# A change to a kernel

A Trainium2 kernel in raw Bass. Each change is traced through the code before it is run; then its result is given, and at the end why.

## The inputs

From the reference program:

~~~python
kernel_name = 'mk_xattn_seq_d2_seqx_r4_ddf4c1'
~~~

The reference program's inputs, by name, type and shape:

~~~text
x: float32 [4, 512, 256]
ctx_768: float32 [4, 1601, 192]
L0_xattn_Wq1: float32 [256, 1024]
L0_xattn_Wk1: float32 [256, 1024]
L0_xattn_Wv1: float32 [256, 1024]
L0_xattn_Wo1: float32 [1024, 256]
L0_xattn_bo1: float32 [256]
L0_xattn_Wq2: float32 [256, 1024]
L0_xattn_Wk2: float32 [192, 1024]
L0_xattn_Wv2: float32 [192, 1024]
L0_xattn_Wo2: float32 [1024, 256]
L0_xattn_bo2: float32 [256]
L0_xattn_Wp: float32 [256, 2048]
L0_xattn_bp: float32 [2048]
L0_xattn_Wf: float32 [1024, 256]
L0_xattn_bf: float32 [256]
L0_xattn_g1: float32 [256]
L0_xattn_b1: float32 [256]
L0_xattn_g2: float32 [256]
L0_xattn_b2: float32 [256]
L0_xattn_g3: float32 [256]
L0_xattn_b3: float32 [256]
L1_xattn_sq_w: float32 [256, 256]
L1_xattn_sk_w: float32 [256, 256]
L1_xattn_sv_w: float32 [256, 256]
L1_xattn_so_w: float32 [256, 256]
L1_xattn_so_b: float32 [256]
L1_xattn_cq_w: float32 [256, 256]
L1_xattn_ck_w: float32 [192, 256]
L1_xattn_cv_w: float32 [192, 256]
L1_xattn_co_w: float32 [256, 256]
L1_xattn_co_b: float32 [256]
L1_xattn_n1_g: float32 [256]
L1_xattn_n1_b: float32 [256]
L1_xattn_n2_g: float32 [256]
L1_xattn_n2_b: float32 [256]
L1_xattn_n3_g: float32 [256]
L1_xattn_n3_b: float32 [256]
L1_xattn_n4_g: float32 [256]
L1_xattn_n4_b: float32 [256]
L1_xattn_f1_w1: float32 [256, 1024]
L1_xattn_f1_b1: float32 [1024]
L1_xattn_f1_w2: float32 [1024, 256]
L1_xattn_f1_b2: float32 [256]
L1_xattn_f2_w1: float32 [256, 1024]
L1_xattn_f2_b1: float32 [1024]
L1_xattn_f2_w2: float32 [1024, 256]
L1_xattn_f2_b2: float32 [256]
~~~

## The kernel

This version passes the check below. Parts that the changes do not touch are left out, as marked.

~~~python
from contextlib import ExitStack
import concourse.bass as bass
from concourse import mybir
F32 = mybir.dt.float32
F32R = mybir.dt.float32r
ALU = mybir.AluOpType
ACT = mybir.ActivationFunctionType
AX = mybir.AxisListType
P = 128
B = 4
NQ = 512
DIM = 256
KT = DIM // P
# ... lines 14 to 22 left out
BANK = 512
class Attention:
    def __init__(self, name, layer, keys, cross):
        self.name, self.layer, self.keys, self.cross = name, layer, keys, cross
# ... lines 27 to 31 left out
        self.NG = B * self.groups_b
        self.kp = keys + keys % 2
        self.NC = -(-keys // P)
        self.NCP = -(-self.NC // 2)
        self.U = self.NCP * self.G
        self.scale = self.dh ** -0.5
        self.NB = -(-keys // BANK)
        self.blk = keys if self.NB == 1 else 402
        self.block_at = [0] if self.NB == 1 else [0, 400, 800, keys - 402]
        self.rows = self.inner // self.groups_b
# ... lines 42 to 45 left out
SELF0 = Attention("self0", 0, NQ, False)
CROSS0 = Attention("cross0", 0, SC, True)
SELF1 = Attention("self1", 1, NQ, False)
# ... lines 49 to 62 left out
class Program:
    def __init__(self, nc, ins, out, keep):
# ... lines 65 to 68 left out
        self.x = dram("x_scratch", [B, P, KT, NQ], F32)
        self.q, self.k, self.v, self.o = {}, {}, {}, {}
        for a in (SELF0, CROSS0, SELF1, CROSS1):
            self.q[a.name] = [dram(f"q_{p}_{a.name}", [a.NG, a.rows, NQ], F32) for p in ("hi", "lo")]
            self.k[a.name] = [dram(f"k_{p}_{a.name}", [a.NG, a.rows, a.kp], F32) for p in ("hi", "lo")]
            self.v[a.name] = dram(f"v_{a.name}", [a.NG, P, a.NC, P], F32)
            self.o[a.name] = [dram(f"o_{p}_{a.name}", [a.NG, P, NQ], F32) for p in ("hi", "lo")]
        self.maxima = [dram(f"maxima{n}", [32, P], F32) for n in range(2)]
        self.inverse = [dram(f"inverse{n}", [32, P], F32) for n in range(2)]
        self.vec = self.sbuf("vectors", [P, NVEC], F32)
        self.ones = self.sbuf("ones", [P, P], F32)
# ... lines 80 to 82 left out
    def sbuf(self, name, shape, dt):
        return self.keep.enter_context(self.nc.sbuf_tensor(name, shape, dt))
    def sem(self, name):
        handle = self.phase_sems.enter_context(self.nc.semaphore(name))
        self.handles.append(handle)
        return handle
# ... lines 89 to 96 left out
        at = VEC_AT[name] + t
        return self.vec[:, at:at + 1]
def setup_phase(pr):
# ... lines 100 to 102 left out
    with ExitStack() as st:
# ... lines 104 to 109 left out
        def _(pool):
            nc.gpsimd.memset(pr.ones[:], 1.0)
# ... lines 112 to 120 left out
def project_phase(pr, name, after=None, ff=None, attn=None, x_in=None, x_out=None):
# ... lines 122 to 126 left out
    cross = a is not None and a.cross
    qt = a.inner // P if attn else 0
    kcols = ([(0, NQ)] if not cross else [(0, 402), (402, 400), (802, 400), (1202, 400)]) if attn else []
    vhalf = a.inner // min(a.inner, BANK) if attn else 0
    vw = a.inner // vhalf if attn else 0
    NV = a.NC if attn else 0
    AHEAD = {("mean", 0), ("var", 0), ("scale", 0), ("shift", 0), ("after", 0), ("after", 1), ("residual", 0)}
    prologue = [("after", 0), ("after", 1), ("residual", 0)] * bool(after)
    prologue += [("mean", 0), ("var", 0), ("scale", 0), ("shift", 0)]
    qs = [("q", m) for m in range(qt)]
    ks = [("k", m) for m in range(qt * len(kcols))]
    vs = [("v", ch) for ch in range(NV)]
    kvs = sorted(ks + vs, key=lambda step: (step[1] + 0.5) / len(ks if step[0] == "k" else vs))
# ... lines 140 to 151 stand in the diff
        order = ([("swap_x", 0)] + qs[:4] + [("context", 0)] + qs[4:] + [("after", 0), ("after", 1),
                 ("residual", 0)] + kvs[:2] + [("mean", 0)] + kvs[2:5] + [("var", 0)] + kvs[5:8] + [("scale", 0)]
                 + kvs[8:10] + [("shift", 0)] + kvs[10:])
    elif attn:
        order = ([("swap_x", 0)] + qs[:4] + [("mean", 0)] + qs[4:6] + [("var", 0)] + qs[6:] + kvs[:5]
                 + [("scale", 0)] + kvs[5:] + [("shift", 0)])
    else:
        order = gates + [("after", 0)] + outs + [("swap_x", 0), ("after", 1), ("residual", 0), ("mean", 0),
                                                 ("var", 0), ("scale", 0), ("shift", 0)]
    last_order = [s for s in order if s not in AHEAD]
    def d_tiles(kind):
        return {"mean": 1, "var": 1, "q": 1, "k": 1, "out": 1, "gate": int(geglu)}.get(kind, 0)
# ... lines 164 to 166 left out
    ND, NA = sum(d_tiles(k) for k, _ in order), sum(a_tiles(k) for k, _ in order)
    GR = 2 if geglu else 3
    NAB = 2 if after else 4
    NSPLIT = qt * (1 + len(kcols))
    SPL = 4
    VPL = 4 if cross and ff else 2
    uses = [len(range(s, NSPLIT, SPL)) for s in range(SPL)]
    v_uses = [len(range(s, NV, VPL)) for s in range(VPL)]
    split_no = {step: n for n, step in enumerate(s for s in order if s[0] in "qk")}
# ... lines 176 to 179 left out
    def sem(what):
        return pr.sem(f"{name}_{what}")
# ... lines 182 to 187 left out
    HALVES = [slice(0, NQ // 2), slice(NQ // 2, NQ)]
    centred = sem("centred")
    squared, inverted, rooted, scaled = sem("squared"), sem("inverted"), sem("rooted"), sem("scaled")
# ... lines 191 to 195 left out
    with ExitStack() as st:
        def sb(what, shape, dt=F32):
            return st.enter_context(nc.sbuf_tensor(f"{name}_{what}", shape, dt))
# ... lines 199 to 203 left out
        if after:
            ko = after[0].groups_b
            wo = weight(after[1], P, ko, DIM)
# ... lines 207 to 213 left out
        x = sb("x", [P, KT, NQ])
        x_from = sb("x_from", [P, KT, NQ]) if after else x
        xc, sq = sb("xc", [P, KT, NQ]), sb("sq", [P, KT, NQ])
        ud = sq if ff and attn else sb("ud", [P, KT, NQ])
        var, dev = sb("var", [P, NQ]), sb("dev", [P, NQ])
        z = [[sb(f"z{ln}_{h}", [P, KT, NQ], F32R) for h in ("hi", "lo")] for ln in range(n_ln)]
        ln_vectors = [x_[1:3] for x_ in (ff, attn) if x_]
        if after:
            o = [sb(f"o_{h}", [P, ko, NQ], F32R) for h in ("hi", "lo")]
        if ff:
            u = [sb(f"u_{h}", [P, FT, NQ], F32R) for h in ("hi", "lo")]
            gate = sb("gate", [P, GR, NQ])
            uf = sb("uf", [P, 2, NQ]) if geglu else gate
        if attn:
            sp_hi, sp_lo = sb("split_hi", [P, SPL, NQ], F32R), sb("split_lo", [P, SPL, NQ], F32R)
            v_sb = sb("v_sb", [P, VPL, a.groups_b * P])
            if cross:
                ctx_raw = sb("ctx_raw", [P, 2, SCP])
                c = [sb(f"c_{h}", [P, 2, SCP], F32R) for h in ("hi", "lo")]
        ps = st.enter_context(nc.psum_tensor(f"{name}_ps", [P, 8, BANK], F32))
        pieces, split_by = [], {}
        for which, hi, lo, p, t, n in weights:
            src = pr.ins[which].rearrange("(t p) n -> p t n", p=p)
            for_context = cross and which in attn[4:6]
# ... lines 238 to 257 left out
        def product3(out, w, wsl, y, ysl, kts):
            n = 0
            for kt in range(kts):
                for wi, yi in ((0, 0), (0, 1), (1, 0)):
                    last = nc.tensor.matmul(out, w[wi][(slice(None), kt) + wsl], y[yi][(slice(None), kt) + ysl],
                                            start=(n == 0), stop=(n == 3 * kts - 1))
                    n += 1
            return last
        def product5(out, x_, xsl, y, ysl):
# ... lines 267 to 270 left out
            for n, (p_, r_) in enumerate(pairs):
                last = nc.tensor.matmul(out, p_[:, xsl], r_[:, ysl], start=(n == 0), stop=(n == 4))
            return last
# ... lines 274 to 279 left out
        def _(sp):
            def load_x(b):
                sp.dma_start(x_from[:], x_in[bass.ds(b, 1)].rearrange("b p t n -> (b p) t n")).then_inc(x_loaded, 16)
            def load_o(b):
                for h in range(2):
                    sp.dma_start(words(o[h][:]), pr.o[after[0].name][h][bass.ds(b * ko, ko)]
# ... lines 286 to 298 left out
            def element(b, steps, more):
                d = ac = 0
                if after and more:
                    sp.wait_ge(r_read, KT * (b + 1))
                    load_x(b + 1)
                for kind, m in steps:
                    if kind == "swap_x":
# ... lines 306 to 312 left out
                    elif (kind, m) == ("after", 1) and more > 1:
                        sp.wait_ge(r_tile, KT * (b + 2))
                        load_o(b + 2)
                    elif kind == "context":
# ... lines 317 to 319 left out
                    elif kind == "q":
                        store_split(b, (kind, m), d, pr.q[a.name], m, 0, NQ)
# ... lines 322 to 335 left out
            for i, piece in enumerate(pieces):
# ... lines 337 to 339 left out
                if after and i + 1 == min(NR, split_by[after[1]]):
                    load_o(0)
            if cross:
                load_context(0)
            if after:
                sp.wait_ge(r_tile, KT)
                load_o(1)
            with sp.Fori(0, B - 2, 1) as b:
                element(b, order, 2)
            element(B - 2, order, 1)
# ... lines 350 to 367 left out
        def _(pe):
            def element(b, steps):
# ... lines 370 to 378 left out
                def statistic(src):
                    out = d_bank()
                    for kt in range(KT):
                        last = nc.tensor.matmul(out, pr.mean_ones[:], src[:, kt, :],
                                                start=(kt == 0), stop=(kt == KT - 1))
                    last.then_inc(d_tile, 1)
                for kind, m in steps:
                    of = nxt if m == 0 else b
                    if kind == "after":
                        if m == 0:
                            pe.wait_ge(w_split, split_by[after[1]])
# ... lines 390 to 394 left out
                    elif kind == "mean":
                        if m:
                            pe.wait_ge(d_read, 1 + d_count(b, d))
                        elif after:
# ... lines 399 to 402 left out
                    elif kind == "var":
# ... lines 404 to 419 left out
                    elif kind in ("q", "k", "v"):
                        pe.wait_ge(w_split, len(pieces))
                        if kind == "q" or not cross:
# ... lines 423 to 429 left out
                        elif kind == "k":
                            t, c0, w = k_place(m)
                            rows, cols, out = slice(t * P, (t + 1) * P), slice(c0, c0 + w), d_bank()[:, 0:w]
                            if cross:
                                last = product5(out, wk, rows, c, cols)
                            else:
                                last = product3(out, wk, (rows,), src, (cols,), KT)
                            last.then_inc(d_tile, 1)
                        else:
                            r = a.chunk_rows(m)
                            for hf in range(vhalf):
                                rows, cols = slice(m * P, m * P + r), slice(hf * vw, (hf + 1) * vw)
                                out = a_bank()[0:r, 0:vw]
                                if cross:
                                    last = product5(out, c, rows, wv, cols)
                                else:
                                    last = product3(out, src, (rows,), wv, (cols,), KT)
                                last.then_inc(a_tile, 1)
# ... lines 448 to 452 left out
            with pe.Fori(0, B - 1, 1) as b:
                element(b, order)
            element(B - 1, last_order)
        @block.scalar
        def _(act):
            def element(b, steps):
# ... lines 459 to 466 left out
                for kind, m in steps:
                    of = nxt if m == 0 else b
                    if kind == "mean":
# ... lines 470 to 472 left out
                    elif kind == "scale":
                        for n, half in enumerate(HALVES):
                            act.wait_ge(inverted, 2 * ln_no(m, of) + n + 1)
                            nc.scalar.activation(dev[:, half], var[:, half], ACT.Sqrt).then_inc(rooted, 1)
                    elif kind == "shift":
# ... lines 478 to 480 left out
                        for n, half in enumerate(HALVES):
                            act.wait_ge(scaled, 2 * ln_no(m, of) + n + 1)
                            for kt in range(KT):
                                last = nc.scalar.activation(z[m][0][:, kt, half], ud[:, kt, half], ACT.Identity,
                                                            bias=pr.vcol(ln_vectors[m][1], kt))
                            last.then_inc(z_hi_done, 1)
# ... lines 487 to 498 left out
                    elif kind == "context":
                        act.wait_ge(ctx_loaded, 16 * (b + 1))
                        nc.scalar.copy(c[0][:], ctx_raw[:]).then_inc(ctx_hi_done, 1)
                    elif kind in ("q", "k"):
                        n, w = split_no[kind, m], NQ if kind == "q" else k_place(m)[2]
# ... lines 504 to 528 left out
            with act.Fori(0, B - 1, 1) as b:
                element(b, order)
            element(B - 1, last_order)
        @block.vector
        def _(dve):
            def element(b, steps):
# ... lines 535 to 543 left out
                for kind, m in steps:
                    of = nxt if m == 0 else b
                    if kind == "residual":
# ... lines 547 to 549 left out
                        for t in range(KT):
                            dve.wait_ge(r_tile, KT * nxt + t + 1)
                            nc.vector.scalar_tensor_tensor(out=x[:, t, :], in0=ps[:, 6 + t, :],
                                                           scalar=pr.vcol(after[2], t), in1=x_from[:, t, :],
                                                           op0=ALU.add, op1=ALU.add).then_inc(r_read, 1)
                    elif kind == "mean":
                        mean = tile_here()
                        for half in HALVES:
                            for kt in range(KT):
                                last = nc.vector.tensor_tensor(xc[:, kt, half], x[:, kt, half], mean[:, half],
                                                               ALU.subtract)
                            last.then_inc(centred, 1)
                        dve.wait_ge(centred, 2 * ln_no(m, of) + 2)
                        dve.sem_inc(d_read, 1)
                    elif kind == "var":
                        nc.vector.tensor_scalar(var[:], tile_here(), EPS, None, ALU.add).then_inc(d_read, 1)
                        dve.wait_ge(d_read, 1 + d_count(b, d) + 1)
                        for half in HALVES:
                            nc.vector.reciprocal(var[:, half], var[:, half]).then_inc(inverted, 1)
                    elif kind == "scale":
                        for n, half in enumerate(HALVES):
                            dve.wait_ge(rooted, 2 * ln_no(m, of) + n + 1)
                            for kt in range(KT):
                                last = nc.vector.scalar_tensor_tensor(
                                    out=ud[:, kt, half], in0=xc[:, kt, half],
                                    scalar=pr.vcol(ln_vectors[m][0], kt), in1=dev[:, half],
                                    op0=ALU.mult, op1=ALU.mult)
                            last.then_inc(scaled, 1)
                    elif kind == "shift":
                        for n, half in enumerate(HALVES):
                            dve.wait_ge(z_hi_done, 2 * ln_no(m, of) + n + 1)
                            for kt in range(KT):
                                last = nc.vector.scalar_tensor_tensor(
                                    out=z[m][1][:, kt, half], in0=ud[:, kt, half],
                                    scalar=pr.vcol(ln_vectors[m][1], kt), in1=z[m][0][:, kt, half].bitcast(F32),
                                    op0=ALU.add, op1=ALU.subtract)
                        last.then_inc(z_done, 1)
                    elif kind == "gate":
                        if geglu:
# ... lines 589 to 591 left out
                            nc.vector.scalar_tensor_tensor(
                                out=uf[:, m % GR, :], in0=t, scalar=pr.vcol(ff[4], m), in1=gate[:, m % GR, :],
                                op0=ALU.add, op1=ALU.mult).then_inc(d_read, 1)
# ... lines 595 to 598 left out
                    elif kind == "context":
# ... lines 600 to 602 left out
                    elif kind == "out":
                        nc.vector.scalar_tensor_tensor(out=x[:, m, :], in0=tile_here(), scalar=pr.vcol(ff[6], m),
                                                       in1=x[:, m, :], op0=ALU.add, op1=ALU.add)\
                            .then_inc(d_read, 1)
                    elif kind in ("q", "k"):
                        n, w = split_no[kind, m], NQ if kind == "q" else k_place(m)[2]
# ... lines 609 to 626 left out
            with dve.Fori(0, B - 1, 1) as b:
                element(b, order)
            element(B - 1, last_order)
def attend_narrow(pr, name, a):
    nc = pr.nc
    pr.start_phase()
    NC, KP, S, NB, NG = a.NC, a.kp, a.keys, a.NB, a.NG
    SLOTS = 3 if a.cross else 4
# ... lines 635 to 638 left out
    MXB, SCB = 4, 3
    LEAD = 4 if a.cross else 5
    OS = 3
    T = NG * NC
    HALF = NQ // 2
    LAST = a.chunk_rows(NC - 1)
    NV = 1 + (LAST < P)
    BACK = 1 if a.cross else 2
    INVERT_AT = NC + 4 if a.cross else 2 * NC
    HIGH_AT = NC + 10 if a.cross else 3 * NC
    def pairs_by(tau):
        return min(NG * PAIRS, -(-PAIRS * (NC + LEAD + tau + 1) // NC))
    def sem(what):
        return pr.sem(f"{name}_{what}")
    loaded = [sem(f"loaded{s}") for s in range(SLOTS)]
    v_loaded = [sem(f"v_loaded{s}") for s in range(SLOTS)]
    fill_set, minus_set, filled, pad_set = sem("fill_set"), sem("minus_set"), sem("filled"), sem("pad_set")
    item_done, item_read, max_done, turned = sem("item_done"), sem("item_read"), sem("max_done"), sem("turned")
    max_stored, row_loaded = ([sem(f"{what}{n}") for n in range(2)] for what in ("max_stored", "row_loaded"))
    st_done, exp_done, pv_done, pv_copied = sem("st_done"), sem("exp_done"), sem("pv_done"), sem("pv_copied")
    den_loaded, inv_loaded = ([sem(f"{what}{s}") for s in range(OS)] for what in ("den_loaded", "inv_loaded"))
    inverted, inv_stored, divided = sem("inverted"), sem("inv_stored"), sem("divided")
    o_hi_done, o_lo_done = sem("o_hi_done"), sem("o_lo_done")
    o_stored = [sem(f"o_stored{s}") for s in range(OS)]
    with ExitStack() as st:
        def sb(what, shape, dt=F32):
            return st.enter_context(nc.sbuf_tensor(f"{name}_{what}", shape, dt))
        kst = [sb(f"k_stack{s}", [P, 2, KP], F32R) for s in range(SLOTS)]
        qst = [sb(f"q_stack{s}", [P, 2, NQ], F32R) for s in range(SLOTS)]
        v = [sb(f"v{s}", [P, NC, P]) for s in range(SLOTS)]
        prob = sb("prob", [P, RC, 4, BANK])
# ... lines 670 to 672 left out
        o_full = sb("o_full", [P, OS, NQ])
        den, inv = sb("den", [P, OS, 16]), sb("inv", [P, OS, NQ])
        o_hi, o_lo = sb("o_hi", [P, OS, NQ], F32R), sb("o_lo", [P, OS, NQ], F32R)
        mx = st.enter_context(nc.psum_tensor(f"{name}_mx", [P, MXB, BANK], F32))
        sc = st.enter_context(nc.psum_tensor(f"{name}_sc", [P, SCB, BANK], F32))
        pv = st.enter_context(nc.psum_tensor(f"{name}_pv", [P, BANK], F32))
# ... lines 679 to 686 left out
        def _(sp):
# ... lines 688 to 703 left out
            def store_maxima(n):
# ... lines 705 to 707 left out
                sp.dma_start(pr.maxima[n % 2].rearrange("c (b i) -> b c i", b=4), row_turned[:, n % 2, :])\
                    .then_inc(max_stored[n % 2], 16)
            def load_maxima(n):
                sp.wait_ge(max_stored[n % 2], 16 * (n // 2 + 1))
                sp.dma_start(words(qst[n % SLOTS][63:P:64]),
                             pr.maxima[n % 2][0:16].rearrange("(r j t) i -> r j (t i)", r=2, j=2))\
                    .then_inc(row_loaded[n % 2], 16)
            def load_sums(n):
                sp.wait_ge(pv_copied, n + 1)
                sp.dma_start(den[:, n % OS, :], o_full[16:P:32, n % OS, :].rearrange("h (x i) -> h x i", x=32))\
                    .then_inc(den_loaded[n % OS], 16)
            def store_inverses(n):
                sp.wait_ge(inverted, n + 1)
                if n >= 2:
                    sp.wait_ge(inv_loaded[(n - 2) % OS], 16 * ((n - 2) // OS + 1))
                sp.dma_start(pr.inverse[n % 2][0:16].rearrange("c (y i) -> (c y) i", i=16), den[:, n % OS, :])\
                    .then_inc(inv_stored, 16)
            def load_inverses(n):
                sp.wait_ge(inv_stored, 16 * (n + 1))
                if n >= OS:
                    sp.wait_ge(divided, n - OS + 1)
                rows = pr.inverse[n % 2][0:16].rearrange("(h u c) i -> h u (c i)", h=4, u=1)
                sp.dma_start(inv[:, n % OS, :], rows.to_broadcast([4, 32, NQ])).then_inc(inv_loaded[n % OS], 16)
            def store(n):
# ... lines 732 to 734 left out
            def at(step, n):
                if 0 <= n < NG:
                    step(n)
# ... lines 738 to 742 left out
            for i in range(NG + BACK + 1):
                if a.cross:
# ... lines 745 to 747 left out
                    at(store_inverses, i - 1)
                    at(load_inverses, i - 1)
                    at(store_maxima, i + 1)
                    at(load_maxima, i + 1)
                    at(store, i - 1)
                else:
                    at(store_maxima, i + 1)
                    at(store_inverses, i - 2)
                    at(load_maxima, i + 1)
                    at(load_inverses, i - 2)
# ... lines 758 to 760 left out
                    at(store, i - 3)
            for s in range(OS):
                sp.wait_ge(o_stored[s], 32 * len(range(s, NG, OS)))
        @block.gpsimd
        def _(pool):
# ... lines 766 to 769 left out
            nc.gpsimd.memset(row_max[:], 0.0).then_inc(pad_set, 1)
            def divide(i):
                pool.wait_ge(pv_copied, i + 1)
                pool.wait_ge(inv_loaded[i % OS], 16 * (i // OS + 1))
                nc.gpsimd.tensor_tensor(o_full[:, i % OS, :], o_full[:, i % OS, :], inv[:, i % OS, :], ALU.mult)\
                    .then_inc(divided, 1)
            def low_part(i):
                pool.wait_ge(o_hi_done, i + 1)
                nc.gpsimd.tensor_tensor(o_lo[:, i % OS, :], o_full[:, i % OS, :],
                                        o_hi[:, i % OS, :].bitcast(F32), ALU.subtract).then_inc(o_lo_done, 1)
            for i in range(NG):
# ... lines 781 to 783 left out
        def _(pe):
            def maxima(p0, p1):
                for g in range(2 * p0, 2 * p1):
                    i, j, t, nb, r = item_of(g)
                    if g % NI == 0:
                        pe.wait_ge(loaded[i % SLOTS], 16 * 6 * (i // SLOTS + 1))
                    if g == 0:
                        pe.wait_ge(filled, 16 * 5 * SLOTS)
                    if g >= MXB:
                        pe.wait_ge(item_read, g - MXB + 1)
                    rows, at = slice(64 * r, 64 * r + 63), a.block_at[nb]
                    nc.tensor.matmul(mx[:, g % MXB, 0:a.blk], qst[i % SLOTS][rows, j, t * P:(t + 1) * P],
                                     kst[i % SLOTS][rows, j, at:at + a.blk], start=True, stop=True)\
                        .then_inc(item_done, 1)
            def scores(i, ch, j):
# ... lines 799 to 801 left out
                for r in range(2):
# ... lines 803 to 805 left out
                    rows = slice(64 * r, 64 * r + 64)
                    nc.tensor.matmul(sc[0:keys, e % SCB, :], kst[i % SLOTS][rows, j, ch * P:ch * P + keys],
                                     qst[i % SLOTS][rows, j, :], start=True, stop=True).then_inc(st_done, 1)
            def values(tau, half):
                i, ch = divmod(tau, NC)
                keys, cols = a.chunk_rows(ch), slice(half * HALF, (half + 1) * HALF)
                if ch == 0:
                    cols = slice(0, NQ)
# ... lines 814 to 821 left out
                for h in range(4):
                    last = nc.tensor.matmul(pv[32 * h:32 * h + 32, cols], v[i % SLOTS][0:keys, ch, 32 * h:32 * h + 32],
                                            prob[0:keys, tau % RC, h, cols],
                                            start=(ch == 0), stop=(ch == NC - 1 and half == 1))
                last.then_inc(pv_done, 2 if ch == 0 else 1)
            maxima(0, pairs_by(-1))
            for tau in range(T):
                i, ch = divmod(tau, NC)
                p0, p1 = pairs_by(tau - 1), pairs_by(tau)
                cut = p0 + (p1 - p0 + 1) // 2
                scores(i, ch, 0)
                maxima(p0, cut)
# ... lines 834 to 836 left out
                maxima(cut, p1)
                if tau:
                    values(tau - 1, 1)
            values(T - 1, 0)
            values(T - 1, 1)
        @block.scalar
        def _(act):
            def fill_rows():
                act.wait_ge(minus_set, 1)
                for s in range(SLOTS):
                    act.dma_start(words(kst[s][63:P:64]), fill[0:2]).then_inc(filled, 16)
                    for r in range(2):
                        zero = fill[2:17]
                        act.dma_start(words(kst[s][64 * r + 3:64 * r + 60:4]), zero).then_inc(filled, 16)
                        act.dma_start(words(qst[s][64 * r + 3:64 * r + 60:4]), zero[:, :, 0:NQ]).then_inc(filled, 16)
                act.wait_ge(filled, 16 * 5 * SLOTS)
            def raw_copy(i):
# ... lines 854 to 856 left out
                nc.scalar.copy(o_full[:, i % OS, :], pv[:]).then_inc(pv_copied, 1)
            def high_part(i):
                act.wait_ge(divided, i + 1)
                if i >= OS:
                    act.wait_ge(o_stored[i % OS], 32 * (i // OS))
                nc.scalar.copy(o_hi[:, i % OS, :], o_full[:, i % OS, :]).then_inc(o_hi_done, 1)
            fill_rows()
            for tau in range(T):
# ... lines 865 to 867 left out
                if tau >= HIGH_AT and (tau - HIGH_AT) % NC == 0:
                    high_part((tau - HIGH_AT) // NC)
# ... lines 870 to 877 left out
            raw_copy(NG - 1)
            for i in range((T - 1 - HIGH_AT) // NC + 1, NG):
                high_part(i)
        @block.vector
        def _(dve):
            def turn(i):
                dve.wait_ge(item_read, (i + 1) * NI)
# ... lines 885 to 890 left out
            def invert(i):
                dve.wait_ge(den_loaded[i % OS], 16 * (i // OS + 1))
                nc.vector.reciprocal(den[:, i % OS, :], den[:, i % OS, :]).then_inc(inverted, 1)
            def blocks(g0, g1):
                for g in range(g0, g1):
                    i, j, t, nb, r = item_of(g)
                    c = 8 * r + 4 * j + t
                    dst = blk_max[:, i % 2, c, nb:nb + 1] if NB > 1 else row_max[:, i % 2, c:c + 1]
                    dve.wait_ge(item_done, g + 1)
                    nc.vector.reduce_max(dst, mx[:, g % MXB, 0:a.blk], AX.X).then_inc(item_read, 1)
                    if g % NI == NI - 1:
                        turn(i)
            dve.wait_ge(pad_set, 1)
            blocks(0, 2 * pairs_by(-1))
            for tau in range(T):
                if tau >= INVERT_AT and (tau - INVERT_AT) % NC == 0:
                    invert((tau - INVERT_AT) // NC)
                blocks(2 * pairs_by(tau - 1), 2 * pairs_by(tau))
            for i in range((T - 1 - INVERT_AT) // NC + 1, NG):
                invert(i)
def attend_wide(pr, name, a):
    nc = pr.nc
    pr.start_phase()
    NC, NCP, KP, S, NB, NG = a.NC, a.NCP, a.kp, a.keys, a.NB, a.NG
    SLOTS = 3 if a.cross else 5
    RC = 3 if a.cross else 4
    OS = 3 if a.cross else 4
    PAIRS = 4 * NB
    NI = 2 * PAIRS
    E = 2 * NC
    MXB, SCB = 4, 3
    LEAD = 3
# ... lines 923 to 937 stand in the diff
    loaded2 = [sem(f"loaded_second{s}") for s in range(SLOTS)]
    v_loaded = [sem(f"v_loaded{s}") for s in range(SLOTS)]
    minus_set, pad_set = sem("minus_set"), sem("pad_set")
    item_done, item_read, max_done, turned = sem("item_done"), sem("item_read"), sem("max_done"), sem("turned")
    max_stored, row_loaded = ([sem(f"{what}{n}") for n in range(2)] for what in ("max_stored", "row_loaded"))
# ... lines 943 to 950 stand in the diff
        def sb(what, shape, dt=F32):
            return st.enter_context(nc.sbuf_tensor(f"{name}_{what}", shape, dt))
        kst = [sb(f"k_stack{s}", [P, 2, KP], F32R) for s in range(SLOTS)]
        qst = [sb(f"q_stack{s}", [P, 2, NQ], F32R) for s in range(SLOTS)]
        k2 = [sb(f"k_second{s}", [65, 2, KP], F32R) for s in range(SLOTS)]
# ... lines 956 to 966 stand in the diff
        pv = st.enter_context(nc.psum_tensor(f"{name}_pv", [P, BANK], F32))
        block = st.enter_context(nc.Block())
        def pair_of(p):
            i, m = divmod(p, PAIRS)
            return i, m // NB, m % NB
        def step_of(i, cp, k, h):
            return i * E + 4 * cp + 2 * k + h
        def prob_of(w, h):
            return prob[:, w % RC, h]
        @block.sync
        def _(sp):
# ... lines 978 to 996 left out
                    sp.wait_ge(pv_done, (n - SLOTS + 1) * NC)
                sp.dma_start(v[s][:, 0:full, :], vs[:, 0:full, :]).then_inc(v_loaded[s], 16)
                if full < NC:
                    sp.dma_start(v[s][0:LAST, full:NC, :], vs[0:LAST, full:NC, :]).then_inc(v_loaded[s], 16)
            def store_maxima(n):
                sp.wait_ge(turned, n + 1)
                if n >= 2:
                    sp.wait_ge(row_loaded[n % 2], 16 * (n // 2))
                sp.dma_start(pr.maxima[n % 2].rearrange("c (b i) -> b c i", b=4), row_turned[:, n % 2, :])\
                    .then_inc(max_stored[n % 2], 16)
            def load_maxima(n):
# ... lines 1008 to 1025 stand in the diff
                    sp.dma_start(dst[n], words(src[:, n % OS, :])).then_inc(o_stored[n % OS], 16)
            def at(step, n):
                if 0 <= n < NG:
                    step(n)
            for n in range(SLOTS - 1):
                load_kq(n)
                load_second(n)
                load_v(n)
# ... lines 1034 to 1046 stand in the diff
                else:
                    at(store_maxima, i + 1)
                    at(load_maxima, i + 1)
# ... lines 1050 to 1066 stand in the diff
            def add(i, m):
                cp, h = pool_sums[m]
                pool.wait_ge(exp_done, step_of(i, cp, 1, h) + 1)
                if cp == 1:
                    if i:
                        pool.wait_ge(merged, (i - 1) * 2 + h + 1)
                    other = prob_of(i * NCP, h)
                else:
                    pool.wait_ge(pool_sum, i * len(pool_sums) + m - 1)
                    other = prob_sum[:, h]
                nc.gpsimd.tensor_tensor(prob_sum[:, h], prob_of(i * NCP + cp, h), other, ALU.add)\
# ... lines 1078 to 1086 stand in the diff
                    add(i, m)
                    if not dve_sums:
                        merge(i, m)
        @block.tensor
        def _(pe):
            def maxima(p0, p1):
                for p in range(p0, p1):
                    i, t, nb = pair_of(p)
                    if p % PAIRS == 0:
                        pe.wait_ge(loaded[i % SLOTS], 16 * 6 * (i // SLOTS + 1))
                    for h in range(2):
                        n = 2 * place(p) + h
                        if n >= MXB:
                            pe.wait_ge(item_read, n - MXB + 1)
                        rows, at = slice(64 * h, 64 * h + 64), a.block_at[nb]
                        nc.tensor.matmul(mx[:, n % MXB, 0:a.blk], qst[i % SLOTS][rows, h, t * P:(t + 1) * P],
                                         kst[i % SLOTS][rows, h, at:at + a.blk], start=True, stop=True)\
                            .then_inc(item_done, 1)
            def scores(w, k, h):
                i, cp = divmod(w, NCP)
# ... lines 1107 to 1109 left out
                    pe.wait_ge(row_loaded[i % 2], 16 * (i // 2 + 1))
                    if i == 0:
                        pe.wait_ge(minus_set, SLOTS)
                keys, k0 = a.chunk_rows(ch), ch * P
                if e >= SCB:
                    pe.wait_ge(exp_done, e - SCB + 1)
                out = sc[0:keys, e % SCB, :]
                nc.tensor.matmul(out, kst[s][:, h, k0:k0 + keys], qst[s][:, h, :], start=True, stop=False)
                nc.tensor.matmul(out, k2[s][:, h, k0:k0 + keys], q2[s][:, h, :], start=False, stop=True)\
                    .then_inc(st_done, 1)
            def denominators(i):
                n = 2 * den_place(i)
# ... lines 1122 to 1131 stand in the diff
                for ch in a.pair(cp):
                    if ch == 0:
                        pe.wait_ge(v_loaded[i % SLOTS], 16 * NV * (i // SLOTS + 1))
                        if i:
                            pe.wait_ge(pv_copied, i)
                    pe.wait_ge(exp_done, step_of(i, cp, ch % 2, 1) + 1)
                    keys = a.chunk_rows(ch)
                    for h in range(2):
                        last = nc.tensor.matmul(pv[64 * h:64 * h + 64, :], v[i % SLOTS][0:keys, ch, 64 * h:64 * h + 64],
                                                prob_of(w, h)[0:keys, ch % 2, :], start=(ch == 0), stop=(ch == NC - 1))
                    last.then_inc(pv_done, 1)
            def sums_at(w):
                if w >= DEN_AT and (w - DEN_AT) % NCP == 0 and (w - DEN_AT) // NCP < NG:
                    denominators((w - DEN_AT) // NCP)
            maxima(0, pairs_by(-1))
            for w in range(T):
# ... lines 1148 to 1159 stand in the diff
            def raw_copy(i):
                act.wait_ge(pv_done, (i + 1) * NC)
                if i >= OS:
                    act.wait_ge(o_lo_done, i - OS + 1)
                nc.scalar.copy(o_full[:, i % OS, :], pv[:]).then_inc(pv_copied, 1)
            def high_part(i):
                act.wait_ge(divided, i + 1)
                if i >= OS:
                    act.wait_ge(o_stored[i % OS], 32 * (i // OS))
                nc.scalar.copy(o_hi[:, i % OS, :], o_full[:, i % OS, :]).then_inc(o_hi_done, 1)
            def prob_free(w, h):
                i, cp = divmod(w, NCP)
# ... lines 1172 to 1177 left out
            for w in range(T):
                i, cp = divmod(w, NCP)
                if cp == 1 and i:
                    raw_copy(i - 1)
                if w >= HIGH_AT and (w - HIGH_AT) % NCP == 0:
                    high_part((w - HIGH_AT) // NCP)
# ... lines 1184 to 1192 left out
            raw_copy(NG - 1)
            for i in range((T - 1 - HIGH_AT) // NCP + 1, NG):
                high_part(i)
        @block.vector
        def _(dve):
            def turn(i):
                dve.wait_ge(item_read, 2 * place(i * PAIRS + PAIRS - 1) + 2)
# ... lines 1200 to 1203 left out
                    dve.wait_ge(max_stored[i % 2], 16 * (i // 2))
                nc.vector.transpose(row_turned[:, i % 2, :], row_max[:, i % 2, :]).then_inc(turned, 1)
            def blocks(p0, p1):
                for p in range(p0, p1):
                    i, t, nb = pair_of(p)
                    for h in range(2):
                        n, c = 2 * place(p) + h, 4 * h + t
                        dst = blk_max[:, i % 2, c, nb:nb + 1] if NB > 1 else row_max[:, i % 2, c:c + 1]
                        dve.wait_ge(item_done, 2 * p + h + 1)
                        nc.vector.reduce_max(dst, mx[:, n % MXB, 0:a.blk], AX.X).then_inc(item_read, 1)
                    if p % PAIRS == PAIRS - 1:
                        turn(i)
# ... lines 1216 to 1228 stand in the diff
                    dve.wait_ge(exp_done, step_of(i, cp, 0, h) + 1)
# ... lines 1230 to 1245 stand in the diff
                nc.vector.tensor_tensor(o_lo[:, i % OS, :], o_full[:, i % OS, :],
                                        o_hi[:, i % OS, :].bitcast(F32), ALU.subtract).then_inc(o_lo_done, 1)
# ... lines 1248 to 1258 stand in the diff
                late(low_part, w, HIGH_AT)
def build(nc, ins, out):
    with ExitStack() as keep:
        pr = Program(nc, ins, out, keep)
        w0, w1 = "L0_xattn_", "L1_xattn_"
        setup_phase(pr)
        project_phase(pr, "p0", x_in=ins["x"],
                      attn=(SELF0, w0 + "g1", w0 + "b1", w0 + "Wq1", w0 + "Wk1", w0 + "Wv1"))
        attend_wide(pr, "a0", SELF0)
        project_phase(pr, "p1", x_in=ins["x"], x_out=pr.x, after=(SELF0, w0 + "Wo1", w0 + "bo1"),
                      attn=(CROSS0, w0 + "g2", w0 + "b2", w0 + "Wq2", w0 + "Wk2", w0 + "Wv2"))
        attend_wide(pr, "a1", CROSS0)
        project_phase(pr, "p2", x_in=pr.x, x_out=pr.x, after=(CROSS0, w0 + "Wo2", w0 + "bo2"),
# ... lines 1272 to 1274 left out
        project_phase(pr, "p3", x_in=pr.x, x_out=pr.x, after=(SELF1, w1 + "so_w", w1 + "so_b"),
# ... lines 1276 to 1278 left out
        project_phase(pr, "p4", x_in=pr.x, x_out=out, after=(CROSS1, w1 + "co_w", w1 + "co_b"),
# ... lines 1280 to 1283 left out
def kernel(**inputs):
# ... lines 1285 to 1296 left out
    arrays["vec"] = _np.ascontiguousarray(
        _np.concatenate([arr[n].reshape(w, P) for n, w in VECTORS]).T)
# ... lines 1299 to 1310 left out
    out = nc.dram_tensor("out_x", (B, P, KT, NQ), F32, kind="ExternalOutput").ap()
# ... lines 1312 to 1314 left out
    return _np.ascontiguousarray(got.transpose(0, 3, 2, 1).reshape(B, NQ, DIM))
~~~

## The check

Each version is built for the chip and then run in the instruction-level simulator with its race detector on. The run must end, and the outputs must be finite and agree with the reference within bounds. A version can fail by a data race, a semaphore race, a deadlock, NaN or inf, wrong values, a read of memory that it has not written, or a refusal by the build. The simulator fills memory that was never written with NaN and refuses most reads of bytes that still belong to an earlier tile.

## Change 1, to the kernel above

~~~diff
--- before.py
+++ after.py
@@ -140,12 +140,12 @@
     gates = [("gate", m) for m in range(FT)] + [("gate_end", 0)]
     outs = [("out", m) for m in range(KT)]
     if ff and attn and cross:
-        order = (gates[:1] + [("context", 0)] + gates[1:] + outs + [("after", 0), ("mean", 1), ("swap_x", 0)]
+        order = (gates[:1] + [("context", 0)] + gates[1:] + [("after", 0)] + outs + [("mean", 1), ("swap_x", 0)]
                  + ks[:2] + [("var", 1), ("after", 1)] + ks[2:4] + [("scale", 1)] + ks[4:6] + [("shift", 1)]
                  + ks[6:] + [("residual", 0)] + qs + [("mean", 0)] + vs[:3] + [("var", 0)] + vs[3:6]
                  + [("scale", 0)] + vs[6:8] + [("shift", 0)] + vs[8:])
     elif ff and attn:
-        order = (gates + outs + [("after", 0), ("mean", 1), ("swap_x", 0), ("var", 1), ("after", 1),
+        order = (gates + [("after", 0)] + outs + [("mean", 1), ("swap_x", 0), ("var", 1), ("after", 1),
                                  ("scale", 1), ("shift", 1), ("residual", 0)] + qs[:1] + [("mean", 0)] + qs[1:]
                  + ks[:1] + [("var", 0)] + ks[1:] + vs[:2] + [("scale", 0), ("shift", 0)] + vs[2:])
     elif attn and cross:
@@ -923,15 +923,17 @@
     T = NG * NCP
     LAST = a.chunk_rows(NC - 1)
     NV = 1 + (LAST < P)
-    DEN_AT, DIVIDE_AT, HIGH_AT = NCP + 2, NCP + 5, NCP + 6
+    DEN_AT, DIVIDE_AT, HIGH_AT = NCP + 2, NCP + 3, NCP + 4
     pool_sums = [(cp, h) for cp in range(1, min(NCP, 6)) for h in range(2)]
     dve_sums = [(cp, h) for cp in range(6, NCP) for h in range(2)]
     def pairs_by(w):
         return min(NG * PAIRS, -(-PAIRS * (NCP + LEAD + w + 1) // NCP))
+    def cut(w):
+        return (pairs_by(w - 1) + pairs_by(w) + 1) // 2
     def place(p):
-        return p + sum(pairs_by(i * NCP + DEN_AT - 1) <= p for i in range(NG))
+        return p + sum(cut(i * NCP + DEN_AT) <= p for i in range(NG))
     def den_place(i):
-        return pairs_by(i * NCP + DEN_AT - 1) + i
+        return cut(i * NCP + DEN_AT) + i
     def sem(what):
         return pr.sem(f"{name}_{what}")
     loaded = [sem(f"loaded{s}") for s in range(SLOTS)]
@@ -943,8 +945,6 @@
     st_done, exp_done, pv_done, pv_copied = sem("st_done"), sem("exp_done"), sem("pv_done"), sem("pv_copied")
     pool_sum, dve_sum, merged, den_done = sem("pool_sum"), sem("dve_sum"), sem("merged"), sem("den_done")
     inverted, inv_turned = sem("inverted"), sem("inv_turned")
-    inv_stored = [sem(f"inv_stored{n}") for n in range(2)]
-    inv_loaded = [sem(f"inv_loaded{s}") for s in range(OS)]
     divided, o_hi_done, o_lo_done = sem("divided"), sem("o_hi_done"), sem("o_lo_done")
     o_stored = [sem(f"o_stored{s}") for s in range(OS)]
     with ExitStack() as st:
@@ -956,11 +956,13 @@
         q2 = [sb(f"q_second{s}", [65, 2, NQ], F32R) for s in range(SLOTS)]
         v = [sb(f"v{s}", [P, NC, P]) for s in range(SLOTS)]
         prob = sb("prob", [P, RC, 2, 2, BANK])
-        prob_sum, chunk_sum = sb("prob_sum", [P, 2, 2, BANK]), sb("chunk_sum", [P, 2, NQ])
+        prob_sum = sb("prob_sum", [P, 2, 2, BANK])
+        CS = 1 if a.cross else 2
+        chunk_sum = sb("chunk_sum", [P, CS, 2, NQ])
         blk_max = sb("blk_max", [P, 2, 8, NB]) if NB > 1 else None
         row_max, row_turned = sb("row_max", [P, 2, 32]), sb("row_turned", [P, 2, 32])
-        inv_cols, inv_rows = sb("inv_cols", [P, 2, 32]), sb("inv_rows", [P, 2, 32])
-        o_full, inv = sb("o_full", [P, OS, NQ]), sb("inv", [P, OS, NQ])
+        den, inv_cols, inv = sb("den", [P, NQ]), sb("inv_cols", [P, 16]), sb("inv", [P, NQ])
+        o_full = sb("o_full", [P, OS, NQ])
         o_hi, o_lo = sb("o_hi", [P, OS, NQ], F32R), sb("o_lo", [P, OS, NQ], F32R)
         mx = st.enter_context(nc.psum_tensor(f"{name}_mx", [P, MXB, BANK], F32))
         sc = st.enter_context(nc.psum_tensor(f"{name}_sc", [P, SCB, BANK], F32))
@@ -1008,18 +1010,6 @@
                 sp.wait_ge(max_stored[n % 2], 16 * (n // 2 + 1))
                 sp.dma_start(words(q2[n % SLOTS][64:65]), pr.maxima[n % 2][0:8].rearrange("(o h t) i -> o h (t i)", o=1, h=2))\
                     .then_inc(row_loaded[n % 2], 16)
-            def store_inverses(n):
-                sp.wait_ge(inv_turned, n + 1)
-                if n >= 2:
-                    sp.wait_ge(inv_loaded[(n - 2) % OS], 16 * ((n - 2) // OS + 1))
-                sp.dma_start(pr.inverse[n % 2].rearrange("c (b i) -> b c i", b=4), inv_rows[:, n % 2, :])\
-                    .then_inc(inv_stored[n % 2], 16)
-            def load_inverses(n):
-                sp.wait_ge(inv_stored[n % 2], 16 * (n // 2 + 1))
-                if n >= OS:
-                    sp.wait_ge(divided, n - OS + 1)
-                rows = pr.inverse[n % 2][0:8].rearrange("(h u t) i -> h u (t i)", h=2, u=1)
-                sp.dma_start(inv[:, n % OS, :], rows.to_broadcast([2, 64, NQ])).then_inc(inv_loaded[n % OS], 16)
             def store(n):
                 sp.wait_ge(o_lo_done, n + 1)
                 for dst, src in zip(pr.o[a.name], (o_hi, o_lo)):
@@ -1034,13 +1024,11 @@
                 if n == 0:
                     store_maxima(0)
                     load_maxima(0)
-            for i in range(NG + 4):
+            for i in range(NG + 3):
                 if a.cross:
                     at(load_kq, i + SLOTS - 1)
                     at(load_second, i + SLOTS - 1)
                     at(load_v, i + SLOTS - 1)
-                    at(store_inverses, i - 1)
-                    at(load_inverses, i - 1)
                     at(store_maxima, i + 1)
                     at(load_maxima, i + 1)
                     at(store, i - 1)
@@ -1050,17 +1038,14 @@
                     at(load_kq, i + SLOTS - 1)
                     at(load_second, i + SLOTS - 1)
                     at(load_v, i + SLOTS - 1)
-                    at(store_inverses, i - 2)
-                    at(load_inverses, i - 2)
-                    at(store, i - 4)
+                    at(store, i - 3)
             for s in range(OS):
                 sp.wait_ge(o_stored[s], 32 * len(range(s, NG, OS)))
         @block.gpsimd
         def _(pool):
             pr.clear_old(pool)
             nc.gpsimd.memset(row_max[:], 0.0).then_inc(pad_set, 1)
-            nc.gpsimd.memset(inv_cols[:], 0.0).then_inc(pad_set, 1)
-            pool.wait_ge(pad_set, 2)
+            pool.wait_ge(pad_set, 1)
             for s in range(SLOTS):
                 nc.gpsimd.memset(k2[s][64:65].bitcast(F32), -1.0).then_inc(minus_set, 1)
                 pool.wait_ge(minus_set, s + 1)
@@ -1078,9 +1063,9 @@
                     .then_inc(pool_sum, 1)
             def merge(i, h):
                 pool.wait_ge(pool_sum, i * 2 + h + 1)
-                if i:
-                    pool.wait_ge(den_done, i)
-                nc.gpsimd.tensor_tensor(chunk_sum[:, h, :], prob_sum[:, h, 0, :], prob_sum[:, h, 1, :], ALU.add)\
+                if i >= CS:
+                    pool.wait_ge(den_done, i - CS + 1)
+                nc.gpsimd.tensor_tensor(chunk_sum[:, i % CS, h, :], prob_sum[:, h, 0, :], prob_sum[:, h, 1, :], ALU.add)\
                     .then_inc(merged, 1)
             for i in range(NG):
                 for m in range(len(pool_sums)):
@@ -1122,10 +1107,8 @@
                 pe.wait_ge(merged, 2 * (i + 1))
                 pe.wait_ge(item_read, n - MXB + 1)
                 for h in range(2):
-                    for t in range(4):
-                        c = 4 * h + t
-                        last = nc.tensor.matmul(mx[:, n % MXB, c:c + 1], chunk_sum[:, h, t * P:(t + 1) * P],
-                                                pr.ones[:, 0:1], start=True, stop=True)
+                    last = nc.tensor.matmul(mx[64 * h:64 * h + 64, n % MXB, :], pr.ones[:, 0:64],
+                                            chunk_sum[:, i % CS, h, :], start=True, stop=True)
                 last.then_inc(den_done, 1)
             def values(w):
                 i, cp = divmod(w, NCP)
@@ -1148,12 +1131,13 @@
                 for ch in a.pair(w % NCP):
                     for h in range(2):
                         scores(w, ch % 2, h)
-                sums_at(w)
-                maxima(pairs_by(w - 1), pairs_by(w))
+                maxima(pairs_by(w - 1), cut(w))
                 if w:
                     values(w - 1)
+                sums_at(w)
+                maxima(cut(w), pairs_by(w))
             values(T - 1)
-            for w in range(T, NG * NCP + DEN_AT):
+            for w in range(T, T + DEN_AT):
                 sums_at(w)
         @block.scalar
         def _(act):
@@ -1216,13 +1200,13 @@
             def invert(i):
                 n = 2 * den_place(i)
                 dve.wait_ge(den_done, i + 1)
-                if i >= 2:
-                    dve.wait_ge(inv_turned, i - 1)
-                nc.vector.reciprocal(inv_cols[:, i % 2, 0:8], mx[:, n % MXB, 0:8]).then_inc(item_read, 2)
+                nc.vector.transpose(den[:], mx[:, n % MXB, :]).then_inc(item_read, 2)
                 dve.wait_ge(item_read, n + 2)
-                if i >= 2:
-                    dve.wait_ge(inv_stored[i % 2], 16 * (i // 2))
-                nc.vector.transpose(inv_rows[:, i % 2, :], inv_cols[:, i % 2, :]).then_inc(inv_turned, 1)
+                nc.vector.reciprocal(inv_cols[:], den[:].rearrange("p (k i) -> p k i", i=32)[:, :, 0])\
+                    .then_inc(inverted, 1)
+                dve.wait_ge(inverted, i + 1)
+                nc.vector.transpose(inv[:], inv_cols[:].rearrange("p (k o) -> p k o", o=1).to_broadcast([P, 16, 32]))\
+                    .then_inc(inv_turned, 1)
             def last_sums(i):
                 for n, (cp, h) in enumerate(dve_sums):
                     rows = a.chunk_rows(2 * cp)
@@ -1230,16 +1214,16 @@
                     dve.wait_ge(pool_sum, (i + 1) * len(pool_sums) - 2 + h + 1)
                     nc.vector.tensor_tensor(prob_sum[0:rows, h, 0, :], prob_sum[0:rows, h, 0, :],
                                             prob_of(i * NCP + cp, h)[0:rows, 0, :], ALU.add).then_inc(dve_sum, 1)
-                if i:
-                    dve.wait_ge(den_done, i)
+                if i >= CS:
+                    dve.wait_ge(den_done, i - CS + 1)
                 for h in range(2):
                     dve.wait_ge(dve_sum, 2 * i + h + 1)
-                    nc.vector.tensor_tensor(chunk_sum[:, h, :], prob_sum[:, h, 0, :], prob_sum[:, h, 1, :],
+                    nc.vector.tensor_tensor(chunk_sum[:, i % CS, h, :], prob_sum[:, h, 0, :], prob_sum[:, h, 1, :],
                                             ALU.add).then_inc(merged, 1)
             def divide(i):
                 dve.wait_ge(pv_copied, i + 1)
-                dve.wait_ge(inv_loaded[i % OS], 16 * (i // OS + 1))
-                nc.vector.tensor_tensor(o_full[:, i % OS, :], o_full[:, i % OS, :], inv[:, i % OS, :], ALU.mult)\
+                dve.wait_ge(inv_turned, i + 1)
+                nc.vector.tensor_tensor(o_full[:, i % OS, :], o_full[:, i % OS, :], inv[:], ALU.mult)\
                     .then_inc(divided, 1)
             def low_part(i):
                 dve.wait_ge(o_hi_done, i + 1)
@@ -1248,11 +1232,12 @@
             def late(step, w, at):
                 if w >= at and (w - at) % NCP == 0 and (w - at) // NCP < NG:
                     step((w - at) // NCP)
-            dve.wait_ge(pad_set, 2)
+            dve.wait_ge(pad_set, 1)
             blocks(0, pairs_by(-1))
             for w in range(T + HIGH_AT):
+                blocks(pairs_by(w - 1), cut(w))
                 late(invert, w, DEN_AT)
-                blocks(pairs_by(w - 1), pairs_by(w))
+                blocks(cut(w), pairs_by(w))
                 if dve_sums:
                     late(last_sums, w, NCP + 1)
                 late(divide, w, DIVIDE_AT)
~~~

### Trace

1. Hunks in order.
- `order` in two branches of `project_phase`: `("after", 0)` moves ahead of `outs`. It touches the PE's `after` matmul and its PSUM bank.
- Constants: `DIVIDE_AT` becomes NCP+3 and `HIGH_AT` NCP+4. New `cut(w)`; `place` and `den_place` use it. These index the `mx` banks and the `item_read` values.
- `inv_stored` and `inv_loaded` removed.
- Buffers: `chunk_sum` [P,CS,2,NQ], `den` [P,512], `inv_cols` [P,16], `inv` [P,512]; `inv_rows` goes.
- SP: the DRAM round trip of the inverses is removed, the loop is NG+3, and self stores i-3.
- Pool: one memset and one `pad_set` count fewer; `merge` uses slot i % CS.
- PE: denominators become two [64,512] matmuls into one bank; `sums_at` runs between the two halves of the maxima.
- DVE: `invert` is transpose, reciprocal, transpose; `last_sums`, `divide` and the loop order follow.

2. Project order. Does the moved `after` meet something of `outs`? `residual` reads `ps[:, 6 + t, :]`, so `after` has its own banks. The next o load is issued at `("after", 1)`, after `r_tile` KT*(b+2), and the move does not cross that. `d_tiles` gives `after` 0, so d counts hold. `("mean", 1)` still waits `d_read` on the PE. The last branch, `else`, already has gates, after 0, outs. The PE lines with after's own waits (390-394) are left out. Nothing printed ties them to `outs`.

3. Numbering, self: keys 512, NC=4, NCP=2, PAIRS=4, so pairs_by(w)=12+2w and cut(w)=11+2w before saturation. DEN_AT=4. Den 0 runs at w=4: cut(4)=19, `den_place`=19, n=38, bank 2. Before it the PE issued pairs 0..18, items 0..37. Pair 19 has place 20, items 40 and 41. Number 39 is a phantom, paid by `.then_inc(item_read, 2)`. Den i: cut(2i+4)+i = 19+5i, for example 34 at i=3, n=68, bank 0. At saturation cut is 4·NG, and den_place is 4·NG+i, above every pair. PE and DVE both put den between the halves, so DVE has made n increments before invert and `wait_ge(item_read, n + 2)` is exact.

4. Bank reuse: den waits `item_read` n-3, so item n-4 of that bank has been read. The next matmul in that bank, item n+4, waits n+1, reached only when the transpose adds its 2. Other live items lie in other banks. `blocks` waits `item_done` 2p+h+1, which den does not increment. `turn` waits 2*place+2, the same numbering.

5. The den matmul: lhsT `pr.ones[:, 0:64]` (K=128, M=64), rhs 512 fp32 columns, one bank exactly. Outputs start at partitions 0 and 64. Does the second `start=True` hurt the first? By the Trainium skill's PSUM page a first matmul clears written-bits only on the quadrants it writes, and no data; the two halves use different quadrants and nothing accumulates. Both halves fill all 128 partitions, so the transpose reads no unwritten byte. `ones` is set in `setup_phase`.

6. Values: mx[p,q]=den_h(q) for p in head h. The skill's VectorE page gives independent 32×32 blocks. den[32a+r, 32b+c] = den_h(32b+r); column 0 of each block gives [P,16]. After the reciprocal, the broadcast input [P,16,32] holds 1/den(32b+r) on row r; its block transpose gives inv[p, 32b+c] = 1/den(32b+c). Heads span 64 partitions, so no block mixes heads. `divide` multiplies matching columns.

7. Legality: VectorE may read PSUM, one PSUM input. The reciprocal reads stride 32 from SBUF with shape [P,16] on both sides. The second transpose has a 3-D step-0 input and a 2-D output of equal count, 512. Whether the builder demands equal shapes for `transpose` is not stated; this stays the residual build risk. Space shrinks: self 12800 to 12352 bytes per partition, cross 10752 to 8256.

8. Single buffers on DVE. `den`: reciprocal waits `item_read` n+2 after its writer; the next transpose comes after `wait_ge(inverted, i + 1)`. `inv_cols`: written before that wait, and read by the transpose whose `inv_turned` i+1 is awaited in divide(i). Self: divide(i) at w=5+2i, invert(i+1) at w=6+2i. Cross: 10+7i against 16+7i. `inv`: does invert(i+1) overwrite it under divide(i)? No wait on `divided` stands in self, since low_part(i) follows invert(i+1) in the same trip. However the intervening `wait_ge(inverted, i + 2)` needs a later DVE instruction to complete, and the PSUM page calls VectorE strict FIFO, the assumption `last.then_inc(centred, 1)` already rests on. Ordered.

9. `chunk_sum`: merge(i) waits `den_done` i-CS+1, so the den that read slot i % CS has finished. Self i=2: waits 1, den 0 used slot 0. Cross CS=1, i=1: `last_sums` waits 1. `prob_sum` reuse still waits `merged`. PE reads after `merged` 2(i+1).

10. Deadlock, self. PE den(i) at w=4+2i needs merged(i), which needs exps of trip 2i+1 and den i-2. Those are behind it. ACT raw_copy(i) at w=2i+3 needs values(2i+1), issued at PE w=2i+2. DVE divide(i) at 5+2i needs that and invert at 4+2i. ACT high_part(i) at 6+2i stops until DVE w=5+2i ends, which needs only PE trip 5+2i, whose last values call needs exps of 4+2i. No cycle. low_part(i) at 6+2i follows high_part, which precedes that trip's exps.

11. Cross, NCP=7. raw_copy(i) at 8+7i, last_sums 8+7i, invert 9+7i, divide 10+7i, high_part and low_part 11+7i. Scores at 9+7i need the prob slot of cp 6, freed by `last_sums` one trip earlier. The body of `prob_free` is left out, but its users keep their trips.

12. SP. Self trip i ends in store(i-3), which waits low_part at w=2i. The next trip's store_maxima(i+2) uses turned from w=2i, and PE needs the row at w=2i+4. load_kq(i+5) feeds pair 4i+20, first issued at w=2i+5. Last trip NG+2 stores NG-1. Cross store(i-1) waits w=4+7i; load_kq(i+3) is first needed at 11+7i. The removed SP waits guarded only the DMAs of the removed DRAM round trip.

13. Tail: the PE runs `sums_at` to T+DEN_AT-1; the last den is at T-NCP+DEN_AT. DVE runs to T+HIGH_AT-1, covering low_part(NG-1). `pad_set` reaches 1, and both waits are 1.

14. Weighing: no fault follows from the printed lines. The riskiest new access is the single `inv` rewritten by invert(i+1) after divide(i), closed by `dve.wait_ge(inverted, i + 1)` on a FIFO engine. The broadcast transpose's shape handling remains a modest build risk. The forecast is a pass.

Verdict before the run: it passes the check (chance of passing: 82 in 100).

### Result

The version passed the check. It also gave the right result on a Trainium2 chip.

## Why change 1 passed

A near version failed with a data race:

~~~text
RaceCondition: Single-core race (core 0)
READ(a0_inv) without proper synchronization with prior op WRITE(a0_inv) which is DVE instruction #559, but this READ is only synchronized with DVE instructions through #558.
Prior Instruction I-6263 : DVE StreamTranspose wait:S[a0_inverted]>=29 out=[dt.float32@a0_inv_set:[[512, 128], [1, 512]]] in=[dt.float32@a0_inv_cols_set:[[16, 128], [1, 16], [0, 32]]]  update:S[a0_inv_turned]++1
[cut]
~~~

From that version to this one:

~~~diff
--- before.py
+++ after.py
@@ -924,5 +924,5 @@
     LAST = a.chunk_rows(NC - 1)
     NV = 1 + (LAST < P)
-    DEN_AT, DIVIDE_AT, HIGH_AT = NCP + 2, NCP + 4, NCP + 5
+    DEN_AT, DIVIDE_AT, HIGH_AT = NCP + 2, NCP + 3, NCP + 4
     pool_sums = [(cp, h) for cp in range(1, min(NCP, 6)) for h in range(2)]
     dve_sums = [(cp, h) for cp in range(6, NCP) for h in range(2)]
~~~

The riskiest change is the buffer: `o_full[:, i % OS, :]` was multiplied by `inv[:, i % OS, :]`, now by the single `inv[:]`. For the inverse, `divide(i)` waits only `dve.wait_ge(inv_turned, i + 1)`, which a later inverse also satisfies. So `invert(i+1)` must be issued after `divide(i)`. The rule comes from the code.

In self attention NCP is 2. `invert(i+1)` runs at w = 4 + 2(i+1) = 6+2i. With `DIVIDE_AT` = NCP+3, `divide(i)` runs at 5+2i, one trip earlier. The rewrite then follows `dve.wait_ge(inverted, i + 1)` for the next i, behind the divide on a queue the Trainium skill's PSUM page calls strict FIFO.

The near version's NCP+4 puts `divide(i)` at 6+2i, where `late(invert, w, DEN_AT)` stands earlier in the trip. Its message fits: the StreamTranspose waiting `S[a0_inverted]>=29` is `invert(28)`, and the unsynchronised reader of `a0_inv` is `divide(27)`, the next read of `inv` in that trip, which waits for 28 only. Order alone would also give it the wrong inverse; wrong values there, and that version on a chip, are not run. Earlier trips escape the detector because `blocks(cut(w), pairs_by(w))` stands between the two and, at w = 6+2i, ends in `turn`, whose `item_read` wait needs a reduction issued after the transpose. Index 28 is the first with no pairs left if NG is 32, a number that is not printed. Cross is clear either way: 10+7i or 11+7i against 16+7i.

The trace in hindsight. Step 8 decided it: "divide(i) at w=5+2i, invert(i+1) at w=6+2i" is the exact margin the near version loses. The numbers in steps 3, 4, 7, 9, 10 and 12 recount correctly.

Loose in step 11: "Scores at 9+7i need the prob slot". `scores` writes `sc`, and `prob_free` stands on the ACT queue, so the exponentials need the slot; the score matmuls depend on it only through `pe.wait_ge(exp_done, e - SCB + 1)`.

Step 2 leaned on left-out `after` waits, step 10 on the unseen place of the exponentials in the ACT trip, step 11 on `prob_free`. The pass settles the builder doubt of step 7: the broadcast [P,16,32] input to `transpose` is accepted, and the chip gave the right result.

To carry over. When a rotating buffer becomes a single one, compare for each loop shape the trip of the next write with the trip of the previous read, and their order inside a shared trip, since a count wait of at least i+1 does not hold back the write of i+1.
